# A change to a kernel

A Trainium2 kernel in raw Bass. Each change is traced through the code before it is run; then its result is given, and at the end why.

## The inputs

From the reference program:

~~~python
kernel_name = 'mk_audio_tower_d2_tok_audfeat1024_r4_02861c'
~~~

The reference program's inputs, by name, type and shape:

~~~text
x: float32 [4, 128, 750]
L0_tok_W: float32 [256, 128]
L0_tok_b: float32 [256]
L0_attn_Wq: float32 [256, 256]
L0_attn_bq: float32 [256]
L0_attn_Wk: float32 [256, 256]
L0_attn_bk: float32 [256]
L0_attn_Wv: float32 [256, 256]
L0_attn_bv: float32 [256]
L0_attn_Wo: float32 [256, 256]
L0_attn_bo: float32 [256]
L0_ffn_w_router: float32 [256, 8]
L0_ffn_fc1_w: float32 [8, 256, 512]
L0_ffn_fc2_w: float32 [8, 256, 256]
L0_ffn_gate_w: float32 [256, 512]
L0_ffn_up_w: float32 [256, 512]
L0_ffn_down_w: float32 [512, 256]
L1_attn_Wq: float32 [512, 256]
L1_attn_Wkv_down: float32 [64, 256]
L1_attn_Wk_up: float32 [512, 64]
L1_attn_Wv_up: float32 [512, 64]
L1_attn_Wo: float32 [256, 512]
L1_ffn_W_fc: float32 [1024, 256]
L1_ffn_ln_w: float32 [1024]
L1_ffn_ln_b: float32 [1024]
L1_ffn_W_proj: float32 [256, 1024]
~~~

## The kernel

This version passes the check below. Parts that the changes do not touch are left out, as marked.

~~~python
from contextlib import ExitStack
import numpy as np
import concourse.bass as bass
from concourse import mybir
F32 = mybir.dt.float32
F32R = mybir.dt.float32r
I32 = mybir.dt.int32
U32 = mybir.dt.uint32
ALU = mybir.AluOpType
ACT = mybir.ActivationFunctionType
AX = mybir.AxisListType
B, C, T, D = 4, 128, 750, 256
TT = 125
NT = T // TT
NG = B * NT
KD = D // 128
E, I, ISH = 8, 256, 512
# ... lines 18 to 24 left out
HALF = T // 2
# ... lines 26 to 36 left out
def build(nc, a, out, stop="F"):
    with ExitStack() as ctx:
# ... lines 39 to 56 left out
        xT = sb("xT", [128, KD, T])
# ... lines 58 to 71 left out
        fc1, fc2, gate, up, down, end = lay(
            late_at, ("fc1", [E, KD, 2 * I], F32), ("fc2", [E, KD, D], F32), ("gate", [KD, ISH], F32),
            ("up", [KD, ISH], F32), ("down", [ISH // 128, D], F32))
        assert end <= late_at + KB
        act_s, x_all, after_rows = lay(early_at, ("act_s", [ISH // 128, 2 * HALF], F32), ("x_all", [NG, D], F32))
        xT_late, end = lay(after_rows, ("xT_late", [KD, B * HALF], F32))
# ... lines 78 to 82 left out
        wq1, wk_up, wv_up, wo1, end = lay(
            early_at + 4 * 2 * HALF * ISH // 128, ("wq1", [LH, D], F32), ("wk_up", [LH, LAT], F32),
# ... lines 85 to 115 left out
        silu_s = sb("silu_s", [128, 2, HALF])
# ... lines 117 to 128 left out
        before = sb("before", [128, TT])
# ... lines 130 to 158 left out
        def bank(i, lo=0, hi=BANK, p0=0, p1=128):
            return PS[p0:p1, i * BANK + lo:i * BANK + hi]
# ... lines 161 to 178 left out
        gu_mm, silu_s_ready, act_s_ready, down_mm, h_shared = (sem("gu_mm"), sem("silu_s_ready"), sem("act_s_ready"),
                                                               sem("down_mm"), sem("h_shared"))
# ... lines 181 to 208 left out
        CUTS = ((0, HALF), (HALF, T))
# ... lines 210 to 216 left out
        def rsqrt(dve, var, y, e, t, seq, at, steps=None):
            for k in range(LN_CHAIN) if steps is None else steps:
                if k and steps is None:
                    dve.wait_ge(seq, at + k)
                if k == 0:
                    op = dve.tensor_scalar(e, var, LN_EPS, None, ALU.add)
                elif k == 1:
                    op = dve.tensor_scalar(y.bitcast(I32), e.bitcast(I32), 1, None, ALU.logical_shift_right)
                elif k == 2:
                    op = dve.tensor_scalar(y.bitcast(I32), y.bitcast(I32), -1.0, float(RSQRT_SEED), ALU.mult, ALU.add)
                elif k % 3 == 0:
                    op = dve.scalar_tensor_tensor(t, y, 0.5, y, ALU.mult, ALU.mult)
                elif k % 3 == 1:
                    op = dve.tensor_tensor(t, t, e, ALU.mult)
                else:
                    op = dve.scalar_tensor_tensor(y, t, 1.5, y, ALU.subtract, ALU.mult, reverse0=True)
                op.then_inc(seq, 1)
        LN_CALL = 2 * NT + LN_CHAIN
        R_CALL = 2 * NT + 3
        LNX_CALL = 6 + LN_CHAIN
        LNF_CALL = 9 + LN_CHAIN + 1
        def layernorm(dve, g0, at, times, n=NT, seq=ln_seq, ready=xn_ready):
            for t in range(n):
                dve.bn_stats(bn6[0:TT, t, :], h[0:TT, g0 + t, :]).then_inc(seq, 1)
            wait_apart(dve, "dve", seq, at + n, times)
            for t in range(n):
                dve.bn_aggr(mv[0:TT, t, :], bn6[0:TT, t, :]).then_inc(seq, 1)
            dve.wait_ge(seq, at + 2 * n)
            rsqrt(dve, mv[0:TT, 0:n, 1], yr[0:TT, 0:n], ve[0:TT, 0:n], yt[0:TT, 0:n], seq, at + 2 * n)
            dve.wait_ge(seq, at + 2 * n + LN_CHAIN)
            for t in range(n):
                dve.tensor_scalar(xn[0:TT, t, :], h[0:TT, g0 + t, :], mv[0:TT, t, 0:1], yr[0:TT, t:t + 1],
                                  ALU.subtract, ALU.mult).then_inc(ready, 1)
        block = ctx.enter_context(nc.Block())
        @block.sync
        def _(sp):
# ... lines 253 to 262 left out
            for w, n in ((gate, "gate"), (up, "up"), (down, "down")):
# ... lines 264 to 273 left out
            def load(j, p):
                sp.dma_start(xg[:, p, :], xs_dram[bass.ds(j * SLOT, SLOT), :]).then_inc(xg_loaded[p], 16)
            if stop != "A":
                sp.wait_ge(scattered, 16 * 2 * NG)
                sp.wait_ge(down_mm, NG)
# ... lines 279 to 285 left out
                with sp.Fori(1, NSLOT // 2) as i:
# ... lines 287 to 293 left out
            if stop == "F":
                with sp.Fori(0, NGR) as g:
                    sp.wait_ge(h_out, 3 * g + 3)
                    sp.dma_start(out.rearrange("b (t p) d -> p (b t) d", p=TT)[:, bass.ds(3 * g, 3), :],
                                 h[0:TT, bass.ds(3 * g, 3), :]).then_inc(stored, 16)
# ... lines 299 to 309 left out
        def _(pool):
# ... lines 311 to 331 left out
            with pool.Fori(0, B) as b:
                for t in range(NT):
                    pool.wait_ge(xn_ready, NT * b + t + 1)
                    pool.tensor_tensor(h[0:TT, b * NT + t, :], h[0:TT, b * NT + t, :], bo0[0:TT, :], ALU.add)\
# ... lines 336 to 338 left out
            with pool.Fori(0, B) as b:
# ... lines 340 to 345 left out
            for t in range(NG):
                for c in range(2):
                    pool.indirect_dma_start(
                        out=xs_dram[:, :], out_offset=bass.IndirectOffsetOnAxis(ap=row[0:TT, c, t:t + 1], axis=0),
# ... lines 350 to 352 left out
            def gather(b):
                for i in range(NT):
# ... lines 355 to 357 left out
                    for c in range(2):
                        pool.indirect_dma_start(
                            out=ring[0:TT, i, c, :], out_offset=None, in_=ys_dram[:, :],
                            in_offset=bass.IndirectOffsetOnAxis(ap=row[0:TT, c, t:t + 1], axis=0))\
# ... lines 362 to 373 left out
            def combine(b, i):
                t = b * NT + i
                pool.wait_ge(gathered[i], 32 * (b + 1))
                pool.tensor_tensor(ring[0:TT, i, :, :], ring[0:TT, i, :, :],
                                   share[0:TT, :, t:t + 1].to_broadcast([TT, 2, D]), ALU.mult).then_inc(rows_scaled, 1)
                pool.wait_ge(rows_scaled, t - NT + 1)
                for c in range(2):
                    if c:
                        pool.wait_ge(h_moe, 2 * t + 1)
                    pool.tensor_tensor(h[0:TT, t, :], ring[0:TT, i, c, :], h[0:TT, t, :], ALU.add).then_inc(h_moe, 1)
# ... lines 384 to 396 left out
            with pool.Fori(0, NG) as t:
                pool.wait_ge(fx_ready, t + 1)
                pool.tensor_tensor(h[0:TT, t, :], h[0:TT, t, :], b_out[0:TT, :], ALU.add).then_inc(h_biased2, 1)
            pool.wait_ge(passed["pool"], passes["pool"])
        @block.vector
        def _(dve):
            dve.memset(decay[:, :], 1.0 - ALPHA).then_inc(const_made, 1)
            dve.wait_ge(wA_loaded, WA)
            dve.tensor_scalar(bq0s[:, :], bq0[:, :], 1.0 / 16, None, ALU.mult).then_inc(const_made, 1)
# ... lines 406 to 408 left out
            def averages(b):
                ew, at = 6 * b, b % B
                dve.tensor_scalar(x_scaled[:, :], x_in[:, at, :], ALPHA / 2, None, ALU.mult).then_inc(ew_step, 1)
                dve.tensor_scalar(fwd[:, 0:1], x_in[:, at, 0:1], 0.5, None, ALU.mult).then_inc(ew_step, 1)
                dve.tensor_scalar(bwd[:, T - 1:T], x_in[:, at, T - 1:T], 0.5, None, ALU.mult).then_inc(ew_step, 1)
                dve.wait_ge(ew_step, ew + 3)
                dve.tensor_tensor_scan(fwd[:, 1:T], decay[:, 0:1].to_broadcast([128, T - 1]), x_scaled[:, 1:T],
                                       fwd[:, 0:1], ALU.mult, ALU.add).then_inc(ew_step, 1)
                dve.tensor_tensor_scan(bwd[:, T - 2::-1], decay[:, 0:1].to_broadcast([128, T - 1]),
                                       x_scaled[:, T - 2::-1], bwd[:, T - 1:T], ALU.mult, ALU.add).then_inc(ew_step, 1)
                dve.wait_ge(ew_step, ew + 5)
                dve.tensor_tensor(ewma[:, :], fwd[:, :], bwd[:, :], ALU.add).then_inc(ew_step, 1)
            def dve_tok(b, t, at):
                dve.wait_ge(tok_mm, NT * b + t + 1)
                dve.tensor_tensor(h[0:TT, b * NT + t, :], bank(at, 0, D, 0, TT), b_tok[0:TT, :], ALU.add)\
# ... lines 424 to 429 left out
            with dve.Fori(0, B) as b:
                averages(b + 1)
                for t in range(NT):
                    dve.wait_ge(v_mm, NT * b + t + 1)
                    dve.tensor_tensor(v0[0:TT, t, :], bank(t, 0, D, 0, TT), bv0[0:TT, :], ALU.add).then_inc(v_ready, 1)
                def dve_scores(i):
# ... lines 436 to 438 left out
                    dve.tensor_tensor(diag, diag, mask[0:TT, :], ALU.add).then_inc(s_masked, 1)
# ... lines 440 to 447 left out
                def dve_h(i):
                    dve.wait_ge(wo_mm, NT * b + i + 1)
                    dve.wait_ge(h_biased, NT * b + i + 1)
                    dve.tensor_tensor(h[0:TT, b * NT + i, :], bank(7, D, 2 * D, 0, TT), h[0:TT, b * NT + i, :],
                                      ALU.add).then_inc(h_attn, 1)
                dve_scores(0)
                dve_scores(1)
                for i in range(NT + 2):
# ... lines 456 to 472 left out
                    if i == 5:
# ... lines 474 to 477 left out
                        for t in range(NT):
                            dve.tensor_scalar(xn[0:TT, t, :], h[0:TT, (b + 1) * NT + t, :], mv[0:TT, t, 0:1],
                                              yr[0:TT, t:t + 1], ALU.subtract, ALU.mult).then_inc(xn_ready, 1)
            if stop == "A":
                return
            MB = ISH // 128
            def dve_act_s(c, half, m):
                dve.wait_ge(silu_s_ready, MB * c + m + 1)
                dve.tensor_tensor(act_s[:, m, half * HALF:(half + 1) * HALF], silu_s[:, m % 2, :],
                                  bank(2 * (m % 3) + 1, 0, HALF), ALU.mult).then_inc(act_s_ready, 1)
            def dve_h_shared(c, b, half):
                for t in range(3):
                    dve.wait_ge(down_mm, 3 * c + t + 1)
                    hh = h[0:TT, b * NT + half * 3 + t, :]
                    dve.tensor_tensor(hh, bank(6 + t % 2, 0, D, 0, TT), hh, ALU.add).then_inc(h_shared, 1)
# ... lines 493 to 495 left out
            with dve.Fori(0, B) as b:
# ... lines 497 to 504 left out
                for t in range(NT):
                    dve.max_index(top_i[0:TT, t, :], top[0:TT, t, :], logits[0:TT, t, :]).then_inc(routed, 1)
                dve.tensor_tensor(gap[0:TT, 0, bass.ds(b * NT, NT)], top[0:TT, :, 1], top[0:TT, :, 0], ALU.subtract)\
                    .then_inc(gap_ready, 1)
                dve.wait_ge(routed, r + 2 * NT)
                dve.tensor_copy(top_f[0:TT, :, :], top_i[0:TT, :, 0:2]).then_inc(routed, 1)
                dve.wait_ge(routed, r + 2 * NT + 1)
                for c in range(2):
                    dve.tensor_tensor(hot[0:TT, c, bass.ds(b * NT, NT), :],
                                      top_f[0:TT, :, c:c + 1].to_broadcast([TT, NT, E]),
                                      iota_e[0:TT, :].unsqueeze(1).to_broadcast([TT, NT, E]), ALU.is_equal)\
                        .then_inc(routed, 1)
                dve.wait_ge(routed, r + R_CALL)
                dve_act_s(b, 0, 0)
                at, nxt = LN_CALL * (B + 2 + b), (b + 1) % B * NT
                for t in range(NT):
                    dve.bn_stats(bn6[0:TT, t, :], h[0:TT, nxt + t, :]).then_inc(ln_seq, 1)
                dve_act_s(b, 0, 1)
                wait_apart(dve, "dve", ln_seq, at + NT, B)
                for t in range(NT):
                    dve.bn_aggr(mv[0:TT, t, :], bn6[0:TT, t, :]).then_inc(ln_seq, 1)
                dve.wait_ge(ln_seq, at + 2 * NT)
                rsqrt(dve, mv[0:TT, 0:NT, 1], yr[0:TT, 0:NT], ve[0:TT, 0:NT], yt[0:TT, 0:NT], ln_seq, at + 2 * NT)
                dve_act_s(b, 0, 2)
                dve.wait_ge(ln_seq, at + LN_CALL)
                dve.wait_ge(x_kept, NT * b + NT)
                for t in range(NT):
                    dve.tensor_scalar(xn[0:TT, t, :], h[0:TT, nxt + t, :], mv[0:TT, t, 0:1], yr[0:TT, t:t + 1],
                                      ALU.subtract, ALU.mult).then_inc(xn_ready, 1)
                    if t == 1:
                        dve_act_s(b, 0, 3)
                dve_h_shared(b, b, 0)
            steps = [0]
            def step(ins):
                steps[0] += 1
                ins.then_inc(rows_step, 1)
                dve.wait_ge(rows_step, steps[0])
            dve.tensor_tensor(hots[0:TT, :, :], hot[0:TT, 0, :, :], hot[0:TT, 1, :, :], ALU.add)\
                .then_inc(hots_ready, 1)
            dve.wait_ge(share_exp, 1)
            step(dve.tensor_scalar(gap[0:TT, 0, :], gap[0:TT, 1, :], 1.0, None, ALU.add))
            step(dve.reciprocal(share[0:TT, 0, 0:NG], gap[0:TT, 0, :]))
            step(dve.tensor_tensor(share[0:TT, 1, 0:NG], share[0:TT, 0, 0:NG], gap[0:TT, 1, :], ALU.mult))
            dve.wait_ge(rank_mm, 1)
            step(dve.tensor_copy(tot[0:TT, :, :], bank(7, 0, NG * E, 0, TT).rearrange("p (t e) -> p e t", e=E)))
            flat = lambda v: v[0:TT, :, :].rearrange("p e t -> p (e t)")
            step(dve.tensor_tensor_scan(flat(incl), flat(restart), flat(tot), 0.0, ALU.mult, ALU.add))
            step(dve.tensor_tensor(over[0:TT, :, :], incl[0:TT, :, NG - 1:NG].to_broadcast([TT, E, NG]),
                                   iota_c[0:TT, :].unsqueeze(1).to_broadcast([TT, E, NG]), ALU.is_gt))
            step(dve.tensor_reduce(n_slots[0:TT, :], over[0:TT, :, :], AX.X, ALU.add))
            step(dve.tensor_tensor_scan(slot_end[0:TT, :], ones[0:TT, 0:E], n_slots[0:TT, :], 0.0, ALU.mult, ALU.add))
            step(dve.tensor_tensor(slot_beg[0:TT, :], slot_end[0:TT, :], n_slots[0:TT, :], ALU.subtract))
            step(dve.tensor_tensor(incl[0:TT, :, :], incl[0:TT, :, :], tot[0:TT, :, :], ALU.subtract))
            step(dve.scalar_tensor_tensor(base[0:TT, :, :], slot_beg[0:TT, :].unsqueeze(2).to_broadcast([TT, E, NG]),
                                          float(SLOT), incl[0:TT, :, :], ALU.mult, ALU.add))
            step(dve.tensor_tensor(place[0:TT, :, :], bank(6, 0, NG * E, 0, TT).rearrange("p (t e) -> p t e", e=E),
                                   base[0:TT, :, :].rearrange("p e t -> p t e"), ALU.add))
            for c in range(2):
                step(dve.tensor_tensor(picked[0:TT, c, :, :], hot[0:TT, c, :, :], place[0:TT, :, :], ALU.mult))
                step(dve.tensor_reduce(row_f[0:TT, c, :], picked[0:TT, c, :, :], AX.X, ALU.add))
            dve.tensor_copy(row[0:TT, :, :], row_f[0:TT, :, :]).then_inc(rows_ready, 1)
            step(dve.tensor_tensor(ended[:, :, :], slot_end[0:1, :].unsqueeze(1).to_broadcast([1, NSLOT, E]),
# ... lines 567 to 576 stand in the diff
            def dve_uT(j, p):
                dve.wait_ge(u_turned, j + 1)
                dve.tensor_copy(uT[:, p, :, :], bank(4 + p, 0, KD * SLOT).rearrange("p (k q) -> p k q", k=KD))\
                    .then_inc(uT_ready, 1)
            dve_expert(0, 0)
            dve_uT(0, 0)
            dve_expert(1, 1)
            with dve.Fori(1, NSLOT // 2) as i:
                for p in range(2):
                    dve_uT(2 * i + p - 1, 1 - p)
                    dve_expert(2 * i + p, p)
            dve_uT(NSLOT - 1, 1)
            dve.wait_ge(wF_loaded, 4 * 16)
            for c, w in enumerate((wf_raw, wp_raw)):
                dve.tensor_reduce(absum[:, c:c + 1], w[:, :], AX.X, ALU.add, apply_absolute_value=True)\
                    .then_inc(absum_ready, 1)
            dve.wait_ge(gamma_mm, 1)
            half = 0.5 / (FH * D)
            dve.tensor_scalar(above[:, :], bank(7, 0, 2), half, GAMMA_EPS / 2, ALU.mult, ALU.add).then_inc(tern_step, 1)
            dve.wait_ge(tern_step, 1)
            dve.tensor_scalar(below[:, :], above[:, :], -1.0, None, ALU.mult).then_inc(tern_step, 1)
            negs = probs[:, :, :].rearrange("p a t -> p (a t)")[:, 0:FH]
            flat_f = w_f[:, :, :].rearrange("p k n -> p (k n)")
            flat_p = w_p[:, :, :].rearrange("p k n -> p (k n)")
            for n in range(4):
                c, lo = n // 2, n % 2 * FH
                w, q = (wf_raw, flat_f) if c == 0 else (wp_raw, flat_p)
                dve.wait_ge(tern_step, 2 + 2 * n)
                dve.tensor_scalar(negs, w[:, lo:lo + FH], below[:, c:c + 1], -1.0, ALU.is_lt, ALU.mult)\
                    .then_inc(tern_step, 1)
                dve.wait_ge(tern_step, 3 + 2 * n)
                dve.scalar_tensor_tensor(q[:, lo:lo + FH], w[:, lo:lo + FH], above[:, c:c + 1], negs,
                                         ALU.is_gt, ALU.add).then_inc(tern_step, 1)
            for t in range(NT):
                dve.wait_ge(gathered[t], 32)
                for c in range(2):
                    if c:
                        dve.wait_ge(h_moe, 2 * t + 1)
                    dve.scalar_tensor_tensor(h[0:TT, t, :], ring[0:TT, t, c, :], share[0:TT, c, t:t + 1],
                                             h[0:TT, t, :], ALU.mult, ALU.add).then_inc(h_moe, 1)
            dve.wait_ge(h_moe, 2 * NT)
            if stop == "M":
                return
            dve.sem_inc(o_ready, 1)
            dve.memset(o_T[:, :, :], 0.0).then_inc(o_zeroed, 1)
            def dve_k(b, c):
                lo, hi = CUTS[c]
                dve.wait_ge(kv_hi, 3 * b + c + 1)
                dve.tensor_tensor(k_lo[:, b % 2, lo:hi], bank(7, 0, hi - lo), k_hi[:, b % 2, lo:hi].bitcast(F32),
                                  ALU.subtract).then_inc(kv_ready, 1)
            def dve_v(b):
                dve.wait_ge(kv_hi, 3 * b + 3)
                dve.tensor_tensor(v_st[0:TT, :, LAT:2 * LAT],
                                  bank(7, 0, NT * LAT, 0, TT).rearrange("p (t l) -> p t l", l=LAT),
                                  v_st[0:TT, :, 0:LAT].bitcast(F32), ALU.subtract).then_inc(kv_ready, 1)
            def dve_q(b, p, c):
                lo, hi = CUTS[c]
                dve.wait_ge(q_hi, 4 * (PAIRS * b + p) + 2 * c + 2)
                for n in range(2):
                    own, other = ((0, 64), (64, 128))[::1 - 2 * n]
                    q = q_st[:, 2 * (p % 2) + n, lo:hi]
                    dve.tensor_tensor(q[other[0]:other[1], :], bank(7, 0, hi - lo, own[0], own[1]),
# ... lines 639 to 653 left out
            def dve_o(g):
                t, n = g % NT, g // NT % 2
                dve.wait_ge(pv1_mm, first + g + 1)
                dve.tensor_reduce(o_T[:, n, t * TT:(t + 1) * TT],
                                  bank(6, 0, 2 * TT).rearrange("p (a q) -> p q a", a=2), AX.X, ALU.add)\
                    .then_inc(o_ready, 1)
            def dve_out(slot, b, i, at=7):
                dve.wait_ge(out1_mm, NT * slot + i + 1)
                hh = h[0:TT, b * NT + i, :]
                dve.tensor_tensor(hh, bank(at, 0, D, 0, TT), hh, ALU.add).then_inc(h_lat, 1)
            def dve_ln(b, s):
                at = LN_CALL * (2 * B + 3 + b)
# ... lines 666 to 672 left out
                if s == STATS_AT[-1] + 1:
                    wait_apart(dve, "dve", ln_seq, at + NT, B)
                    for t in range(NT):
                        dve.bn_aggr(mv[0:TT, t, :], bn6[0:TT, t, :]).then_inc(ln_seq, 1)
                if s in CHAIN_AT:
                    for k in (2 * CHAIN_AT.index(s), 2 * CHAIN_AT.index(s) + 1):
                        dve.wait_ge(ln_seq, at + 2 * NT + k)
                        rsqrt(dve, mv[0:TT, 0:NT, 1], yr[0:TT, 0:NT], ve[0:TT, 0:NT], yt[0:TT, 0:NT], ln_seq,
                              at + 2 * NT, [k])
                if s in NORM_AT:
                    if s == NORM_AT[0]:
                        dve.wait_ge(ln_seq, at + LN_CALL)
                    t = 2 * NORM_AT.index(s)
                    for t in (t, t + 1):
                        dve.tensor_scalar(xn[0:TT, t, :], h[0:TT, nxt + t, :], mv[0:TT, t, 0:1], yr[0:TT, t:t + 1],
                                          ALU.subtract, ALU.mult).then_inc(xn_ready, 1)
# ... lines 689 to 703 left out
            with dve.Fori(0, B) as b:
# ... lines 705 to 734 left out
            def dve_x_part(g, f):
                at = LNX_CALL * g
# ... lines 737 to 739 left out
                elif f == 1:
                    wait_apart(dve, "dve", lnx_seq, at + 3, rounds(g))
                    for t in range(3):
                        dve.bn_aggr(mv[0:TT, t, :], bn6[0:TT, t, :]).then_inc(lnx_seq, 1)
                else:
                    for k in (2 * f - 4, 2 * f - 3):
                        dve.wait_ge(lnx_seq, at + 6 + k)
                        rsqrt(dve, mv[0:TT, 0:3, 1], yr[0:TT, 0:3], ve[0:TT, 0:3], yt[0:TT, 0:3], lnx_seq, at + 6, [k])
            def dve_x_norm(g):
                dve.wait_ge(lnx_seq, LNX_CALL * (g + 1))
                for t in range(3):
                    dve.tensor_scalar(xn[0:TT, t, :], h[0:TT, 3 * g + t, :], mv[0:TT, t, 0:1], yr[0:TT, t:t + 1],
                                      ALU.subtract, ALU.mult).then_inc(fx_ready, 1)
# ... lines 753 to 761 left out
            def dve_norm(g):
                at = LNF_CALL * g
                wait_apart(dve, "dve", lnf_seq, at + 6, rounds(g))
                for t in range(3):
                    dve.bn_aggr(mv_f[0:TT, t, :], bn_f[0:TT, t, :, :].rearrange("p c s -> p (c s)")).then_inc(lnf_seq, 1)
                dve.wait_ge(lnf_seq, at + 9)
                rsqrt(dve, mv_f[0:TT, :, 1], yr_f[0:TT, :], ve_f[0:TT, :], yt_f[0:TT, :], lnf_seq, at + 9)
                dve.wait_ge(lnf_seq, at + 9 + LN_CHAIN)
                dve.scalar_tensor_tensor(nm_f[0:TT, :], mv_f[0:TT, :, 0], -1.0, yr_f[0:TT, :], ALU.mult, ALU.mult)\
                    .then_inc(lnf_seq, 1)
            def dve_n_lo(g, f):
                dve.wait_ge(n_hi_ready, FB * g + f + 1)
                dve.scalar_tensor_tensor(n_lo[:, f, :], bank(f % 2, 0, GT), ln_w[:, f:f + 1],
                                         n_hi[:, f, :].bitcast(F32), ALU.mult, ALU.subtract).then_inc(n_split, 1)
            def dve_out(g, t):
                dve.wait_ge(proj_mm, 3 * g + t + 1)
                dve.wait_ge(h_biased2, 3 * g + t + 1)
                hh = h[0:TT, 3 * g + t, :]
                dve.tensor_tensor(hh, bank(6 + t % 2, 0, D, 0, TT), hh, ALU.add).then_inc(h_out, 1)
# ... lines 781 to 803 left out
            with dve.Fori(0, NGR // 2 - 1) as i:
# ... lines 805 to 807 left out
            dve_step(NGR - 1, 1, False, False)
            dve.wait_ge(passed["dve"], passes["dve"])
        @block.scalar
        def _(act):
            act.wait_ge(const_made, 2)
            act.wait_ge(wA_loaded, WA)
            def act_xT0(b):
                for t in range(NT):
                    act.wait_ge(xn_turned, NT * b + t + 1)
                    act.copy(xT[:, :, t * TT:(t + 1) * TT],
                             bank(t, 0, KD * TT).rearrange("p (k q) -> p k q", k=KD)).then_inc(xT_ready, 1)
            act_xT0(0)
            with act.Fori(0, B) as b:
                for j in range(8):
                    m, half, isk = j // 2 % 2, j % 2, j // 4
                    dst = (kT if isk else qT)[:, m, half * 375:(half + 1) * 375]
                    act.wait_ge(qk_mm, 8 * b + j + 1)
                    act.activation(dst, bank(j, 0, 375), ACT.Identity,
                                   bias=(bk0 if isk else bq0s)[:, m:m + 1], scale=1.0 if isk else 1.0 / 16)\
                        .then_inc(qk_ready, 1)
                def act_exp(i):
                    n, s = (i + 1) * TT, i % 2
                    act.wait_ge(max_ready, NT * b + i + 1)
                    act.activation(probs[0:TT, s, 0:n], bank(2 * s, 0, n, 0, TT), ACT.Exp,
                                   bias=negmax[0:TT, s:s + 1], scale=1.0, accum_out=rowsum[0:TT, s:s + 1])\
                        .then_inc(probs_ready, 1)
                def act_ctx(i):
                    act.wait_ge(pv_mm, NT * b + i + 1)
                    act.wait_ge(rinv_ready, NT * b + i + 1)
                    act.mul(ctxt[0:TT, :], bank(6, 0, D, 0, TT), rinv[0:TT, i % 4:i % 4 + 1]).then_inc(ctx_ready, 1)
                def act_ctxT(i):
                    act.wait_ge(ctx_turned, NT * b + i + 1)
                    act.copy(ctxT[:, :, :], bank(7, 0, KD * TT).rearrange("p (k q) -> p k q", k=KD))\
                        .then_inc(ctxT_ready, 1)
                act_exp(0)
                for i in range(NT + 2):
                    if i + 1 < NT:
                        act_exp(i + 1)
                    if i >= 2:
                        act_ctxT(i - 2)
                    if 1 <= i <= NT:
                        act_ctx(i - 1)
                    if i == NT:
                        act_xT0(b + 1)
            if stop == "A":
                return
            MB = ISH // 128
            def act_silu_s(c, m):
                act.wait_ge(gu_mm, MB * c + m + 1)
                if m >= 2:
                    act.wait_ge(act_s_ready, MB * c + m - 1)
                act.activation(silu_s[:, m % 2, :], bank(2 * (m % 3), 0, HALF), ACT.Silu).then_inc(silu_s_ready, 1)
            with act.Fori(0, B) as b:
                for t in range(NT):
                    act.wait_ge(xn_turned, NT * (b + 1) + NG + t + 1)
                    act.copy(xT[:, :, t * TT:(t + 1) * TT],
                             bank(t, 0, KD * TT).rearrange("p (k q) -> p k q", k=KD)).then_inc(xT_ready, 1)
                act_silu_s(b, 0)
                act.wait_ge(xT_ready, NT * (b + 1) + NG + NT)
                act.copy(xT_late[:, :, bass.ds(b * HALF, HALF)], xT[:, :, HALF:T]).then_inc(x_late, 1)
                for m in range(1, MB):
                    act_silu_s(b, m)
# ... lines 870 to 878 stand in the diff
                    .then_inc(xgT_ready, 1)
            def act_silu(j, p):
                act.wait_ge(fc1_mm, j + 1)
                act.activation(silu[:, p, :], bank(2 + p, 0, I), ACT.Silu).then_inc(silu_ready, 1)
            def act_y(j, p, wait):
                act.wait_ge(fc2_mm, j + 1)
                if wait:
                    act.wait_ge(y_stored[p], 8 * (j - p))
                act.copy(y_out[:, p, :], bank(6 + p, 0, D)).then_inc(y_ready, 1)
            def store_y(j, p):
                act.wait_ge(y_ready, j + 1)
                act.dma_start(ys_dram[bass.ds(j * SLOT, SLOT), :], y_out[:, p, :]).then_inc(y_stored[p], 16)
            act_xgT(0, 0)
            act_silu(0, 0)
            act_xgT(1, 1)
            act_silu(1, 1)
            act_xgT(2, 0)
            act_y(0, 0, False)
            act_silu(2, 0)
            store_y(0, 0)
            act_xgT(3, 1)
            act_y(1, 1, False)
            act_silu(3, 1)
            store_y(1, 1)
            with act.Fori(2, NSLOT // 2) as i:
                for p in range(2):
                    act_xgT(2 * i + p, p)
                    act_y(2 * i + p - 2, p, True)
                    act_silu(2 * i + p, p)
                    store_y(2 * i + p - 2, p)
            for p in range(2):
                act_y(NSLOT - 2 + p, p, True)
                store_y(NSLOT - 2 + p, p)
            if stop == "M":
                return
            act.wait_ge(w_mm, 1)
            for c in range(2):
                act.mul(w_qk[:, 2 * c:2 * c + 2, :, :],
                        bank(c).rearrange("p (n k m) -> p n k m", n=2, k=KD), HD ** -0.5).then_inc(w_folded, 1)
            for c in range(4):
                act.copy(w_vo[:, 2 * c:2 * c + 2, :], bank(2 + c).rearrange("p (n m) -> p n m", n=2))\
                    .then_inc(w_folded, 1)
            def act_xT1(b, t):
                act.wait_ge(xn_turned, NT * b + C_TURNED + t + 2)
                act.copy(xT[:, :, t * TT:(t + 2) * TT],
                         bank(7, 0, KD * 2 * TT).rearrange("p (k q) -> p k q", k=KD)).then_inc(xT_ready, 2)
            def act_k(b, c):
                lo, hi = CUTS[c]
                act.wait_ge(kv_mm, 3 * b + c + 1)
                act.copy(k_hi[:, b % 2, lo:hi], bank(7, 0, hi - lo)).then_inc(kv_hi, 1)
            def act_v(b):
                act.wait_ge(kv_mm, 3 * b + 3)
                act.copy(v_st[0:TT, :, 0:LAT], bank(7, 0, NT * LAT, 0, TT).rearrange("p (t l) -> p t l", l=LAT))\
                    .then_inc(kv_hi, 1)
            def act_q(b, p, c):
                lo, hi = CUTS[c]
                act.wait_ge(q_mm, 2 * (PAIRS * b + p) + c + 1)
                for n, (p0, p1) in enumerate(((0, 64), (64, 128))):
                    act.copy(q_st[p0:p1, 2 * (p % 2) + n, lo:hi], bank(7, 0, hi - lo, p0, p1)).then_inc(q_hi, 1)
            def act_exp1(g):
                act.wait_ge(max1_ready, first + g + 1)
# ... lines 940 to 965 left out
            with act.Fori(0, B) as b:
# ... lines 967 to 1015 left out
            with act.Fori(0, NGR // 2 - 1) as i:
# ... lines 1017 to 1021 left out
        def _(pe):
            pe.wait_ge(wA_loaded, WA)
            pe.wait_ge(ident_made, 4)
            def embed(t, at):
                pe.matmul(bank(at, 0, D, 0, TT), ewma[:, t * TT:(t + 1) * TT], w_tok[:, :],
# ... lines 1027 to 1038 left out
            with pe.Fori(0, B) as b:
                pe.wait_ge(xT_ready, NT * b + NT)
                for j in range(8):
                    m, half, w = j // 2 % 2, j % 2, (wk0 if j // 4 else wq0)
                    for k in range(KD):
                        mm = pe.matmul(bank(j, 0, 375), w[:, k, m * 128:(m + 1) * 128],
                                       xT[:, k, half * 375:(half + 1) * 375], start=k == 0, stop=k == KD - 1)
                    mm.then_inc(qk_mm, 1)
                for t in range(NT):
                    pe.wait_ge(qk_ready, 8 * b + t + 1)
                    for k in range(KD):
                        mm = pe.matmul(bank(t, 0, D, 0, TT), xT[:, k, t * TT:(t + 1) * TT], wv0[:, k, :],
                                       start=k == 0, stop=k == KD - 1)
                    mm.then_inc(v_mm, 1)
                pe.wait_ge(qk_ready, 8 * b + 8)
                pe.wait_ge(v_ready, NT * b + NT)
                def scores(i):
                    n, s = (i + 1) * TT, 2 * (i % 2)
                    if i >= 2:
                        pe.wait_ge(probs_ready, NT * b + i - 1)
                    for lo in range(0, n, BANK):
                        hi = min(n, lo + BANK)
                        for k in range(KD):
                            mm = pe.matmul(bank(s, lo, hi, 0, TT), qT[:, k, i * TT:(i + 1) * TT], kT[:, k, lo:hi],
                                           start=k == 0, stop=k == KD - 1)
                    mm.then_inc(s_mm, 1)
                def turn_probs(i):
                    pe.wait_ge(probs_ready, NT * b + i + 1)
                    if i >= 1:
                        pe.wait_ge(pT_ready, NT * b + i)
                    for k in range(i + 1):
                        mm = pe.transpose(bank(4, k * 128, k * 128 + TT, 0, TT),
                                          probs[0:TT, i % 2, k * TT:(k + 1) * TT], ident[0:TT, 0:TT])
                    mm.then_inc(p_turned, 1)
                def weigh_values(i):
                    pe.wait_ge(pT_ready, NT * b + i + 1)
                    for k in range(i + 1):
                        mm = pe.matmul(bank(6, 0, D, 0, TT), pT[0:TT, i % 2, k, :], v0[0:TT, k, :],
                                       start=k == 0, stop=k == i)
                    mm.then_inc(pv_mm, 1)
                def turn_ctx(i):
                    pe.wait_ge(ctx_ready, NT * b + i + 1)
                    if i >= 1:
                        pe.wait_ge(h_attn, NT * b + i)
                    for k in range(KD):
                        mm = pe.transpose(bank(7, k * TT, (k + 1) * TT), ctxt[0:TT, k * 128:(k + 1) * 128],
                                          ident[0:TT, 0:TT])
                    mm.then_inc(ctx_turned, 1)
                def project(i):
                    pe.wait_ge(ctxT_ready, NT * b + i + 1)
                    for k in range(KD):
                        mm = pe.matmul(bank(7, D, 2 * D, 0, TT), ctxT[:, k, :], wo0[:, k, :],
                                       start=k == 0, stop=k == KD - 1)
                    mm.then_inc(wo_mm, 1)
                scores(0)
                scores(1)
                for i in range(NT + 2):
                    if i < NT:
                        turn_probs(i)
                    if i + 2 < NT:
                        scores(i + 2)
                    if i >= 2:
                        turn_ctx(i - 2)
                    if 1 <= i <= NT:
                        weigh_values(i - 1)
                    if i < 3:
                        pe.wait_ge(ew_step, 6 * (b + 2))
                        for t in (2 * i, 2 * i + 1):
                            if t:
                                pe.wait_ge(h_tok, NT * (b + 1) + t)
                            embed(t, 5)
                    if i >= 2:
                        project(i - 2)
                    if i == NT:
                        turn_x0(b + 1)
                pe.wait_ge(h_attn, NT * b + NT)
# ... lines 1115 to 1128 stand in the diff
                for t in range(3):
                    if t == 2:
                        pe.wait_ge(h_shared, 3 * c + 1)
                    for m in range(MB):
                        mm = pe.matmul(bank(6 + t % 2, 0, D, 0, TT),
                                       act_s[:, m, half * HALF + t * TT:half * HALF + (t + 1) * TT], down[:, m, :],
                                       start=m == 0, stop=m == MB - 1)
                    mm.then_inc(down_mm, 1)
                pe.wait_ge(h_shared, 3 * c + 3)
            pe.wait_ge(wM_loaded, 6 * 16)
            pe.wait_ge(h_attn, NG)
            with pe.Fori(0, B) as b:
                for t in range(NT):
                    pe.wait_ge(xn_ready, NT * (b + 1) + NG + t + 1)
                    for k in range(KD):
                        mm = pe.transpose(bank(t, k * TT, (k + 1) * TT), xn[0:TT, t, k * 128:(k + 1) * 128],
                                          ident[0:TT, 0:TT])
                    mm.then_inc(xn_turned, 1)
                pe.wait_ge(xT_ready, NT * (b + 1) + NG + NT)
                for t in range(NT):
                    for k in range(KD):
# ... lines 1150 to 1156 stand in the diff
            pe.wait_ge(consts_m, 8)
# ... lines 1158 to 1168 stand in the diff
                    mm = pe.transpose(bank(p, k * SLOT, (k + 1) * SLOT), xg[:, p, k * 128:(k + 1) * 128], ident[:, :])
                mm.then_inc(xg_turned, 1)
            def turn_u(j, p):
                pe.wait_ge(u_ready, j + 1)
                for k in range(KD):
                    mm = pe.transpose(bank(4 + p, k * SLOT, (k + 1) * SLOT), u[:, p, k * 128:(k + 1) * 128], ident[:, :])
                mm.then_inc(u_turned, 1)
            def first(j, p, e):
                pe.wait_ge(xgT_ready, j + 1)
                for k in range(KD):
                    mm = pe.matmul(bank(2 + p, 0, 2 * I), xgT[:, p, k, :], fc1[:, e, k, :],
                                   start=k == 0, stop=k == KD - 1)
                mm.then_inc(fc1_mm, 1)
            def second(j, p, e, wait=True):
                pe.wait_ge(uT_ready, j + 1)
                if wait:
                    pe.wait_ge(y_ready, j - 1)
                for k in range(KD):
                    mm = pe.matmul(bank(6 + p, 0, D), uT[:, p, k, :], fc2[:, e, k, :],
                                   start=k == 0, stop=k == KD - 1)
                mm.then_inc(fc2_mm, 1)
            def expert_of(j):
                return pe.value_load(slot_e[0:1, bass.ds(j, 1)], min_val=0, max_val=E - 1)
            pe.wait_ge(rows_ready, 2)
            turn_x(0, 0)
            first(0, 0, expert_of(0))
            turn_x(1, 1)
            turn_u(0, 0)
            first(1, 1, expert_of(1))
            turn_x(2, 0)
            second(0, 0, expert_of(0), False)
            turn_u(1, 1)
            first(2, 0, expert_of(2))
            turn_x(3, 1)
            second(1, 1, expert_of(1), False)
            turn_u(2, 0)
            first(3, 1, expert_of(3))
            with pe.Fori(2, NSLOT // 2) as i:
                for p in range(2):
                    j = 2 * i + p
                    e_second, e_first = expert_of(j - 2), expert_of(j)
                    turn_x(j, p)
                    second(j - 2, p, e_second)
                    turn_u(j - 1, 1 - p)
                    first(j, p, e_first)
            second(NSLOT - 2, 0, expert_of(NSLOT - 2))
            turn_u(NSLOT - 1, 1)
            second(NSLOT - 1, 1, expert_of(NSLOT - 1))
            pe.wait_ge(absum_ready, 2)
            pe.wait_ge(y_ready, NSLOT)
            pe.matmul(bank(7, 0, 2), ones[:, :], absum[:, :], start=True, stop=True).then_inc(gamma_mm, 1)
            pe.wait_ge(tern_step, 1)
            if stop == "M":
                return
            pe.wait_ge(wC_loaded, 7 * 16)
            pe.wait_ge(y_ready, NSLOT)
            for n in range(LH):
                for k in range(KD):
                    col = (n // 2 * KD + k) * 128 + n % 2 * LAT
                    pe.matmul(bank(0, col, col + LAT), wq1[0:HD, n, k * 128:(k + 1) * 128], wk_up[0:HD, n, :],
                              start=True, stop=True)
                mm = pe.matmul(bank(2 + n // 2, n % 2 * D, (n % 2 + 1) * D), wv_up[0:HD, n, :], wo1[0:HD, n, :],
# ... lines 1231 to 1240 left out
            def keys(b, c):
                lo, hi = CUTS[c]
                for k in range(KD):
                    mm = pe.matmul(bank(7, 0, hi - lo), w_kv[:, k, :], xT[:, k, lo:hi], start=k == 0, stop=k == KD - 1)
                mm.then_inc(kv_mm, 1)
            def values():
                for t in range(NT):
                    for k in range(KD):
                        mm = pe.matmul(bank(7, t * LAT, (t + 1) * LAT, 0, TT), xT[:, k, t * TT:(t + 1) * TT],
                                       w_kv[:, k, 0:LAT], start=k == 0, stop=k == KD - 1)
                mm.then_inc(kv_mm, 1)
            def queries(b, p, c):
# ... lines 1253 to 1255 left out
                for k in range(KD):
                    mm = pe.matmul(bank(7, 0, hi - lo), w_qp[:, k, :], xT[:, k, lo:hi], start=k == 0, stop=k == KD - 1)
# ... lines 1258 to 1286 left out
            def project1(p, i, at=7):
                for n in range(2):
                    mm = pe.matmul(bank(at, 0, D, 0, TT), o_T[:, n, i * TT:(i + 1) * TT],
# ... lines 1290 to 1327 left out
            with pe.Fori(0, B) as b:
# ... lines 1329 to 1414 left out
            def step3(g, p, more=True, more2=True, first=False):
                if more:
                    pe.wait_ge(x_split, KD * g + 2 * KD)
                for f in range(FB):
                    turn_n(g, p, f)
                    if more and f < 6:
                        fc(g + 1, 1 - p, *divmod(f, 2))
# ... lines 1422 to 1434 left out
            with pe.Fori(1, NGR // 2 - 1) as i:
# ... lines 1436 to 1439 left out
def layout(x, L0_tok_W, L0_tok_b, L0_attn_Wq, L0_attn_bq, L0_attn_Wk, L0_attn_bk, L0_attn_Wv, L0_attn_bv, L0_attn_Wo,
# ... lines 1441 to 1446 left out
    arrays = dict(
        x=x, tok_wT=np.asarray(L0_tok_W).T, tok_b=L0_tok_b, wq0=kp(L0_attn_Wq), wk0=kp(L0_attn_Wk), wv0=kp(L0_attn_Wv),
        wo0=kp(L0_attn_Wo), bq0=cols(L0_attn_bq), bk0=cols(L0_attn_bk), bv0=L0_attn_bv, bo0=L0_attn_bo,
        router=kp(L0_ffn_w_router), fc1=kp(L0_ffn_fc1_w), fc2=kp(L0_ffn_fc2_w), gate=kp(L0_ffn_gate_w), up=kp(L0_ffn_up_w),
        down=kp(L0_ffn_down_w), wq1=heads(L1_attn_Wq), wkvdT=kp(np.asarray(L1_attn_Wkv_down).T), wk_up=heads(L1_attn_Wk_up),
# ... lines 1452 to 1465 left out
~~~

## The check

Each version is built for the chip and then run in the instruction-level simulator with its race detector on. The run must end, and the outputs must be finite and agree with the reference within bounds. A version can fail by a data race, a semaphore race, a deadlock, NaN or inf, wrong values, a read of memory that it has not written, or a refusal by the build. The simulator fills memory that was never written with NaN and refuses most reads of bytes that still belong to an earlier tile. The race detector takes semaphore waits and drains, with what follows from them, as order. Queue order serves between TensorE's matmuls and transposes, except in the row-tile case below; on another engine it does not order a compute instruction's write after an earlier compute instruction's read, whatever the distance. It also counts as data races, when nothing orders them, two engines on one PSUM bank and 32-partition quadrant, reads included; two matmuls from different row tiles of one tiling mode into one bank and quadrant; and two Pool instructions in which different Q7 cores both read or both write the same 16 partitions, the cores being counted from each operand's start partition. A wait on an engine's compute instruction covers its earlier compute instructions. Most reads of SBUF or PSUM bytes last written under another tensor's name are refused, padding included.

## Change 1, to the kernel above

~~~diff
--- before.py
+++ after.py
@@ -567,10 +567,20 @@
                                    iota_j[0:1, :].unsqueeze(2).to_broadcast([1, NSLOT, E]), ALU.is_le))
             step(dve.tensor_reduce(slot_e_f[:, :], ended[:, :, :], AX.X, ALU.add))
             dve.tensor_scalar(slot_e[:, :], slot_e_f[:, :], float(E - 1), None, ALU.min).then_inc(rows_ready, 1)
-            with dve.Fori(0, B) as b:
-                for m in range(MB):
-                    dve_act_s(b + B, 1, m)
-                dve_h_shared(b + B, b, 1)
+            def dve_h_late(b):
+                for t in range(3):
+                    n = 3 * b + t
+                    dve.wait_ge(down_mm, 3 * B + n + 1)
+                    hh = h[0:TT, b * NT + 3 + t, :]
+                    dve.tensor_tensor(hh, bank(6 + n % 2, 0, D, 0, TT), hh, ALU.add).then_inc(h_shared, 1)
+            for n in range(MB * B):
+                b, m = divmod(n, MB)
+                dve.wait_ge(silu_s_ready, MB * B + n + 1)
+                dve.tensor_tensor(act_s[:, m, b % 2 * HALF:(b % 2 + 1) * HALF], silu_s[:, n % 2, :],
+                                  bank(2 * (n % 3) + 1, 0, HALF), ALU.mult).then_inc(act_s_ready, 1)
+                if b and m == 1:
+                    dve_h_late(b - 1)
+            dve_h_late(B - 1)
             def dve_expert(j, p):
                 dve.wait_ge(silu_ready, j + 1)
                 dve.tensor_tensor(u[:, p, :], silu[:, p, :], bank(2 + p, I, 2 * I), ALU.mult).then_inc(u_ready, 1)
@@ -870,9 +880,11 @@
                 act.wait_ge(x_late, b + 1)
             act.wait_ge(gap_ready, B)
             act.activation(gap[0:TT, 1, :], gap[0:TT, 0, :], ACT.Exp).then_inc(share_exp, 1)
-            with act.Fori(B, 2 * B) as c:
-                for m in range(MB):
-                    act_silu_s(c, m)
+            for n in range(MB * B):
+                act.wait_ge(gu_mm, MB * B + n + 1)
+                if n >= 2:
+                    act.wait_ge(act_s_ready, MB * B + n - 1)
+                act.activation(silu_s[:, n % 2, :], bank(2 * (n % 3), 0, HALF), ACT.Silu).then_inc(silu_s_ready, 1)
             def act_xgT(j, p):
                 act.wait_ge(xg_turned, j + 1)
                 act.copy(xgT[:, p, :, :], bank(p, 0, KD * SLOT).rearrange("p (k q) -> p k q", k=KD))\
@@ -1115,14 +1127,14 @@
             if stop == "A":
                 return
             MB = ISH // 128
-            def gate_up(c, rows):
+            def gate_up(c):
                 for m in range(MB):
                     if m >= 3:
                         pe.wait_ge(act_s_ready, MB * c + m - 2)
                     for w, o in ((gate, 0), (up, 1)):
                         for k in range(KD):
                             mm = pe.matmul(bank(2 * (m % 3) + o, 0, HALF), w[:, k, m * 128:(m + 1) * 128],
-                                           rows(k), start=k == 0, stop=k == KD - 1)
+                                           xT[:, k, 0:HALF], start=k == 0, stop=k == KD - 1)
                     mm.then_inc(gu_mm, 1)
             def down_s(c, half):
                 pe.wait_ge(act_s_ready, MB * c + MB)
@@ -1150,7 +1162,7 @@
                         mm = pe.matmul(bank(6, t * E, (t + 1) * E, 0, TT), xT[:, k, t * TT:(t + 1) * TT],
                                        router[:, k, :], start=k == 0, stop=k == KD - 1)
                 mm.then_inc(router_mm, 1)
-                gate_up(b, lambda k: xT[:, k, 0:HALF])
+                gate_up(b)
                 pe.wait_ge(logits_ready, b + 1)
                 down_s(b, 0)
             pe.wait_ge(hots_ready, 1)
@@ -1158,11 +1170,32 @@
             flat = hots[0:TT, :, :].rearrange("p t e -> p (t e)")
             pe.matmul(bank(6, 0, NG * E, 0, TT), before[0:TT, :], flat, start=True, stop=True)
             pe.matmul(bank(7, 0, NG * E, 0, TT), ones[0:TT, 0:TT], flat, start=True, stop=True).then_inc(rank_mm, 1)
+            def down_late(b):
+                pe.wait_ge(act_s_ready, MB * (B + b + 1))
+                for t in range(3):
+                    n = 3 * b + t
+                    if n >= 2:
+                        pe.wait_ge(h_shared, 3 * B + n - 1)
+                    at = b % 2 * HALF + t * TT
+                    for m in range(MB):
+                        mm = pe.matmul(bank(6 + n % 2, 0, D, 0, TT), act_s[:, m, at:at + TT], down[:, m, :],
+                                       start=m == 0, stop=m == MB - 1)
+                    mm.then_inc(down_mm, 1)
             pe.wait_ge(rows_ready, 1)
             pe.wait_ge(x_late, B)
-            with pe.Fori(0, B) as b:
-                gate_up(b + B, lambda k: xT_late[:, k, bass.ds(b * HALF, HALF)])
-                down_s(b + B, 1)
+            for n in range(MB * B):
+                b, m = divmod(n, MB)
+                if n >= 3:
+                    pe.wait_ge(act_s_ready, MB * B + n - 2)
+                for w, o in ((gate, 0), (up, 1)):
+                    for k in range(KD):
+                        mm = pe.matmul(bank(2 * (n % 3) + o, 0, HALF), w[:, k, m * 128:(m + 1) * 128],
+                                       xT_late[:, k, b * HALF:(b + 1) * HALF], start=k == 0, stop=k == KD - 1)
+                mm.then_inc(gu_mm, 1)
+                if b and m == 0:
+                    down_late(b - 1)
+            down_late(B - 1)
+            pe.wait_ge(h_shared, 6 * B)
             def turn_x(j, p):
                 pe.wait_ge(xg_loaded[p], 8 * (j - p) + 16)
                 for k in range(KD):
~~~

### Trace

1. Hunks in order.
- DVE: the `dve.Fori(0, B)` that called `dve_act_s(b + B, 1, m)` and `dve_h_shared(b + B, b, 1)` becomes sixteen unrolled products. They write `act_s` in half `b % 2`, read `silu_s[:, n % 2, :]` and bank `2 * (n % 3) + 1`, and have `dve_h_late` calls set among them (banks 6 and 7, `h`, `down_mm`, `h_shared`).
- ACT: the Fori over `act_silu_s` becomes sixteen unrolled Silu activations over banks 0, 2, 4 (`gu_mm`, `act_s_ready`, `silu_s_ready`).
- PE: `gate_up` loses its `rows` argument and reads `xT[:, k, 0:HALF]`. Its one printed call is adapted.
- PE: a new `down_late(b)`, then sixteen unrolled gate/up groups over `xT_late`, with `down_late(b - 1)` called after the group with m == 0. A closing `down_late(B - 1)` and `pe.wait_ge(h_shared, 6 * B)` follow.

2. Semaphore values on entry, with B = 4 and MB = 4. The first pass runs c = 0..3. Four `gu_mm`, `silu_s_ready` and `act_s_ready` increments per trip give 16 each. Three `down_mm` and three `h_shared` per trip give 12 each, and `pe.wait_ge(h_shared, 3 * c + 3)` with c = 3 agrees with 12. The new offsets `MB * B` = 16 and `3 * B` = 12 match. Final totals are 32 and 24, so `sp.wait_ge(down_mm, NG)` with NG = 24 still fits.

3. Can PE overwrite a gate/up bank that is still being read? Group n waits for `act_s_ready` at 16 + n - 2, which is product n - 3 done. For n = 3 that is 17, product 0. Product n - 3 itself waited for Silu n - 3, so both readers of the pair are finished. For n = 0, 1, 2 the earlier `down_s(3, 0)` waited for `act_s_ready` at 16. At n = 15 the wait is 29, product 12, also on bank pair 0 and 1. The banks are safe.

4. `silu_s`: does ACT overwrite a slot before DVE reads it? Silu n >= 2 waits for 16 + n - 1, product n - 2 done, which used the same slot. For n = 0 and 1, `gu_mm` at 17 and 18 comes from matmuls issued after PE waited for `act_s_ready` 16, so the old readers are done. Closed by `act.wait_ge(gu_mm, MB * B + n + 1)`.

5. `act_s` halves: product n of trip b writes half `b % 2`. At b = 0 half 0 was last read by `down_s(3, 0)`, and DVE had already waited for `down_mm` 12 in `dve_h_shared(3, 3, 0)`. At b = 2 half 0 holds trip 0's values. DVE would have run `dve_h_late(0)` at n = 5, waiting for `down_mm` up to 15, before product 8. So no overwrite happens early, provided that those waits are met. Both halves lie inside the `[ISH // 128, 2 * HALF]` tensor.

6. Banks 6 and 7 on entry: DVE reads `bank(7, ...)` into `tot` and `bank(6, ...)` into `place` before `row` is written, and PE passes `pe.wait_ge(rows_ready, 1)`. In `down_late`, output n >= 2 waits for `h_shared` at 12 + n - 1, the add n - 2, which used the same bank. The data order is right; whether each wait can be met is the next question.

7. Operands: `xT_late[:, k, b * HALF:(b + 1) * HALF]` is 375 columns, written by ACT in the first pass and covered by `pe.wait_ge(x_late, B)`. A 375-column fp32 output fits a bank, and D = 256 columns fit as well. `h` rows `b * NT + 3 + t` equal the old half-1 rows. All legal.

8. Now the issue orders, by hand. Is every wait reachable?
- PE queue: groups 0, 1, 2, 3, 4, then at n = 4 (b = 1, m = 0) `down_late(0)`, then group 5.
- ACT queue: Silu 0, 1, 2, ...
- DVE queue: products 0 to 5, then at n = 5 (b = 1, m = 1) `dve_h_late(0)`, since the call stands after the product in the loop body.

9. First trips. PE group 3 needs product 0, and group 4 needs `act_s_ready` 18, product 1; both come. After group 4 `gu_mm` is 21. `down_late(0)` waits for `MB * (B + b + 1)` = 20, products 0 to 3, which DVE delivers. t = 0 (n = 0, bank 6) and t = 1 (n = 1, bank 7) have no further wait, so `down_mm` reaches 14.

10. At t = 2, n = 2, PE waits `pe.wait_ge(h_shared, 3 * B + n - 1)`, that is 13. `h_shared` stands at 12, and the thirteenth increment is the first add of `dve_h_late(0)`.

11. DVE has done product 4 (`silu_s_ready` 21). Product 5 then executes `dve.wait_ge(silu_s_ready, MB * B + n + 1)`, 22. Silu 5 waits for `gu_mm` 22. Only PE group 5 gives that increment, and it stands behind `down_late(0)` on the PE queue. DVE does not reach `dve_h_late(0)` before product 5 passes.

12. Could something break the circle? PE waits for `h_shared` 13 from DVE, DVE for Silu 5 from ACT, ACT for group 5 from PE. The engines run in queue order through their waits; the tensor engine page of the Trainium skill grants reordering only to weight loads pulled ahead, with matmuls in program order, and this wait sits before both. Another printed increment of `h_shared` exists only in `dve_h_shared`, whose twelve are spent. The ACT wait `act_s_ready` at 20 for Silu 5 is already met, so it offers no way round.

13. Remaining places: `dve_h_late(B - 1)` and `down_late(B - 1)` after the loops have no such dependency, because no group follows them. Trips b = 2 and 3 would repeat the same cycle, had they been reached. The left-out lines hold nothing that the printed cycle depends on.

14. Weighing: bank, slot and half reuse are all covered by waits, and no unordered access shows up before the stop. The cycle of PE at `down_late(0)` t = 2, DVE at product 5 and ACT at Silu 5 is met on every schedule. The forecast is a hang, with `h_shared` stuck at 12 and `gu_mm` at 21.

Verdict before the run: it deadlocks (chance of passing: 2 in 100).

### Result

The version deadlocked.

~~~text
DeadlockException: Deadlock detected!
simulate(): machine quiescent with 52 timeline(s) still parked — deadlock:
  core 0 I-1616: parked on SemWait { wait: SyncWait { sync_type: semaphore, id: 146, ant_name: Some("silu_s_ready"), wait_mode: sem_ge_imm, wait_value: Some(22), wait_reg: None }, receive_overhead_ns: 7 }
  core 0 I-186: parked on SemWait { wait: SyncWait { sync_type: semaphore, id: 148, ant_name: Some("down_mm"), wait_mode: sem_ge_imm, wait_value: Some(24), wait_reg: None }, receive_overhead_ns: 0 }
  core 0 I-4081: parked on SemWait { wait: SyncWait { sync_type: semaphore, id: 145, ant_name: Some("gu_mm"), wait_mode: sem_ge_imm, wait_value: Some(22), wait_reg: None }, receive_overhead_ns: 4 }
[cut]
~~~

## Trying a fix

Step 11 found it. `silu_s_ready` 22 is DVE at product 5, `gu_mm` 22 is ACT at Silu 5, and `down_mm` 24 is the later `sp` wait. The message is cut before PE's `h_shared` 13. Group 5 must precede `down_late(0)`, matching DVE's `m == 1`.

~~~diff
--- before.py
+++ after.py
@@ -1193,5 +1193,5 @@
                                        xT_late[:, k, b * HALF:(b + 1) * HALF], start=k == 0, stop=k == KD - 1)
                 mm.then_inc(gu_mm, 1)
-                if b and m == 0:
+                if b and m == 1:
                     down_late(b - 1)
             down_late(B - 1)
~~~

Group 5 waits only for product 2, so `gu_mm` reaches 22, product 5 passes and `dve_h_late(0)` frees `down_late(0)`; trips 2 and 3 repeat this. Product 8 still follows `down_mm` 15, so half 0 is free. No count or bank changes, and the tail's `down_late(3)` follows product 15. The remaining risk is a fault beyond the stop that the hang hid, or one resting on left-out lines; a pass is likely. Chance of passing: 91 in 100.

The patched version passed the check.

The run confirms that the hang is gone and that the version passes; it was not run on a chip. The patch cures the ring with every wait kept and gives up only one group's earlier start for `down_late(b - 1)`. "Group 5 must precede `down_late(0)`" is too strong: the code shows another place, the DVE call at `m == 0`, where the adds would need only product 4, from group 4.

## Why change 1 failed

A wait can be met only if nothing that its increment needs is queued behind it on the same engine. The rule comes from the code's waits and each queue's order. Before the change, each trip issued all its gate/up groups before `down_s`, and DVE ran all four products before `dve_h_shared`, so both queues agreed. A chip would hang too: the Trainium skill's page on debugging hangs lists unsatisfiable semaphore waits as a cause (not run).

The trace in hindsight. The forecast of the trace was right. Steps 10 and 11 decided it, and recounting gives the same numbers: 12 + 2 - 1 = 13, 16 + 5 + 1 = 22, and group 4 leaves `gu_mm` at 21. The bank, `silu_s` and `act_s` counts in steps 3 to 6 also hold, and the pass of the patched version showed no second fault behind the hang. Step 13 went beyond the printed text with "The left-out lines hold nothing that the printed cycle depends on"; the results fit it. The message confirms the waits on DVE and ACT; the PE wait for 13 is computed from the code, as its line is cut.

To carry over. When software pipelining moves a producer step and its consumer step, on two engines, into the next trip, follow each wait between their queues by hand, buffer-reuse waits included: the step that raises the awaited count must not need, directly or through a third engine, work that is queued behind that wait.
